# A change to a kernel

A Trainium2 kernel in raw Bass. Each change is traced through the code before it is run; then its result is given, and at the end why.

## The inputs

From the reference program:

~~~python
kernel_name = 'mk_conv_preact_d2_conv_nchw256_r4_b4fd0d'
~~~

The reference program's inputs, by name, type and shape:

~~~text
x: float32 [8, 64, 24, 24]
L0_conv_w_off: float32 [128, 64, 3, 3]
L0_conv_gamma: float32 [64]
L0_conv_beta: float32 [64]
L0_conv_w_pw: float32 [64, 64]
L1_conv_w1: float32 [8, 64]
L1_conv_b1: float32 [8]
L1_conv_w2: float32 [64, 8]
L1_conv_b2: float32 [64]
~~~

## The kernel

This version passes the check below. Parts that the changes do not touch are left out, as marked.

~~~python
import concourse.bass as bass
from concourse import mybir
from contextlib import ExitStack
def deform_conv_then_covariance_attention(nc, x, w_off, gamma, beta, w_pw, w1, b1, w2, b2, out):
    f32 = mybir.dt.float32
    i32 = mybir.dt.int32
    u32 = mybir.dt.uint32
    ALU = mybir.AluOpType
    ACT = mybir.ActivationFunctionType
    AXX = mybir.AxisListType.X
    MAX = bass.bass_isa.ReduceOp.max
    P = 128
    B, C, H, W = x.shape
    HID = w1.shape[0]
    T = B // 2
    PIX = H * W
    HH = H // 2
    Q = HH * W
    GR = W + 4
    GN = GR * GR
    GW = GR * (GR + 1)
    MR, MC = HH + 2, W + 2
    PAIRS = HH + 1
    PC = 2 * W
    CA = (PAIRS + 1) // 2
    BANK = 512
    F0 = BANK - CA * PC
    TP = Q // 3
    MAGIC = 1.5 * 2.0 ** 23
    ITERS = 5
    G2 = B // 2
    OUT_GROUPS = ((0, 3), (3, B))
    OUT_SPLIT = 5
    EPS = 1e-5
    ONE_BITS = 0x3F800000
# ... lines 36 to 38 left out
    w_off_rows = w_off.rearrange("(c par) i kh kw -> par c (i kh kw)", par=2)
    ctx = ExitStack()
    with ctx:
        def sb(name, shape, dt=f32):
            return ctx.enter_context(nc.sbuf_tensor(name, shape, dt))
        def sem(name):
            return ctx.enter_context(nc.semaphore(name))
        xp_ = sb("x_pairs", [P, T, PIX])
        xh = sb("x_halves", [P, B, Q])
        gmap = sb("gmap", [P, B, GW])
        gcol = sb("gmap_columns", [P, 2, GW])
        hmap = sb("hmap", [P, B, MR, MC])
        wn = sb("w_off_natural", [P, C * 9])
        wk = sb("w_off_tap_major", [P, 9, C])
        wt = sb("w_off_taps", [P, 6, P])
        wpn = sb("w_pw_natural", [P, P])
        wpt = sb("w_pw_blocks", [P, P])
        w1n = sb("w1_natural", [HID, 2, C])
        w1t = sb("w1_t", [P, HID])
        w2n = sb("w2_natural", [P, HID])
        w2t = sb("w2_t", [HID, P])
        gb = sb("gamma_beta", [P, 2])
        b1s = sb("b1_col", [HID, 1])
        b2s = sb("b2_col", [P, 1])
        ident = sb("ident", [P, P])
        pairm = sb("mean_of_group_pair", [P, P])
        paird = sb("deviation_from_pair", [P, P])
        halfm = sb("mean_of_halves", [P, P])
        halfd = sb("deviation_from_halves", [P, P])
        quadm = sb("mean_of_group_halves", [P, P])
        quadd = sb("deviation_from_group_halves", [P, P])
        ones = sb("ones", [P, P])
        id64 = sb("ident_per_image", [P, C])
        id15 = sb("ident_times_1_5", [P, C])
        eps = sb("eps", [P, 1])
        neg1 = sb("minus_one", [P, 1])
        iotaq = sb("position", [P, B, Q])
        iotag = sb("map_coordinate", [P, GR])
        f_row0 = sb("offset_row_base", [P, 1])
        chan = sb("channel", [P, 1])
        rowcol0 = sb("first_row_col", [P, 2])
        st1 = sb("gn1_stats", [P, T, 2, 6])
        mv1 = sb("gn1_mean_var", [P, T, 2])
        g1 = sb("gn1_group", [P, 2, T, 2])
        v1 = sb("gn1_var", [P, T])
        r1 = sb("gn1_rstd", [P, T])
        nb1 = sb("gn1_shift", [P, T])
        off = sb("offsets", [P, B, Q, 2])
        ab = sb("abs_offsets", [P, 2, 2, Q])
        pos = sb("positive_offsets", [P, 2, 2, Q])
# ... lines 89 to 129 left out
        YZ = sb("ns_y_z", [P, T, 2, C])
# ... lines 131 to 141 left out
        gmap_d = nc.dram_tensor("gmap_scratch", [B * C, GN], f32).ap()
        off_d = nc.dram_tensor("offset_scratch", [P * B * Q, 2], f32).ap()
        off_dv = off_d.rearrange("(p b q) k -> p b (q k)", p=P, b=B)
        ps = ctx.enter_context(nc.psum_tensor("ps", [P, 8, BANK], f32))
        psf = ps[:, 0:4, :].rearrange("p (u k) n -> p u (k n)", u=2)
        pstat = ps[:, 4, :]
        NS_HALF = ((0, T // 2), (T // 2, T))
        P_BANK, YZ_BANK = (0, 3), (1, 2)
        X1_BANK = (0, 1, 2, 3, 5, 6, 7, 0)
        X1_ACT = (0, 4, 5, 6)
        COV_BANK = (7, 3)
# ... lines 153 to 157 left out
        w_in = sem("w_off_in")
        small_in = sem("small_inputs_in")
        wpn_zero = sem("w_pw_zeroed")
        pool_steps = sem("pool_steps")
        dve_steps = sem("dve_steps")
        act_steps = sem("act_steps")
        consts = sem("constants_ready")
        maps_zero = sem("maps_zeroed")
        mats = sem("averaging_matrices_ready")
        wk_ok = sem("w_off_tap_major_ready")
        wtrans = sem("weights_transposed")
        wready = sem("weights_ready")
        gn1_mv = sem("gn1_mean_var_ready")
        gn1_ps = sem("gn1_group_in_psum")
        gn1_v = sem("gn1_var_ready")
        gn1_sd = sem("gn1_std_ready")
# ... lines 174 to 237 left out
        class Steps:
            def __init__(self, eng, s, base=0, carrier=None):
                self.eng, self.s, self.base, self.n, self.carrier = eng, s, base, 0, carrier
            def then(self, ins):
                self.n = self.n + 1
                ins.then_inc(self.s, 1)
            def wait(self):
                self.eng.wait_ge(self.s, self.base + self.n)
                if self.carrier is not None:
                    self.eng.sem_inc(self.carrier, 1)
            def link(self, ins):
                self.then(ins)
                self.wait()
        def interior(b, p0, r0, c0):
            return gmap[p0:p0 + C, b, 0:GN].rearrange("p (r k) -> p r k", k=GR)[:, r0:r0 + H, c0:c0 + W]
        def conv_window(image_map, first, pairs):
            win = image_map[:, first:first + 2 * GR * pairs].rearrange("p (m k) -> p m k", k=2 * GR)
            return win[:, :, 0:2 * (GR - 2)].rearrange("p m (a k) -> p m a k", a=2)[:, :, :, 0:W]
        def windows(ap, n, step):
            return bass.AP(ap.tensor, ap.offset, [list(ap.ap[0]), [step, n]] + [list(d) for d in ap.ap[1:]])
        def rows(ap):
            return ap.rearrange("p (r k) -> p r k", k=W)
        def rows3(ap):
            return ap.rearrange("p d (r k) -> p d r k", k=W)
        block = ctx.enter_context(nc.Block())
        @block.sync
        def _(sp):
            sp.dma_start(xp_[:, 0, :], x_pair[:, 0, :]).then_inc(x_in[0], 16)
            sp.dma_start(wn[C:P, :], w_off_rows[1]).then_inc(w_in, 16)
            for t in range(1, T):
                sp.dma_start(xp_[:, t, :], x_pair[:, t, :]).then_inc(x_in[t], 16)
            sp.wait_ge(wpn_zero, 1)
            for hh in range(2):
                half = slice(C * hh, C * hh + C)
                sp.dma_start(wpn[half, half], w_pw).then_inc(small_in, 16)
                sp.dma_start(w1n[:, hh, :], w1).then_inc(small_in, 16)
                sp.dma_start(w2n[half, :], w2).then_inc(small_in, 16)
                sp.dma_start(gb[half, 0:1], gamma.rearrange("(c k) -> c k", k=1)).then_inc(small_in, 16)
                sp.dma_start(gb[half, 1:2], beta.rearrange("(c k) -> c k", k=1)).then_inc(small_in, 16)
                sp.dma_start(b2s[half, :], b2.rearrange("(c k) -> c k", k=1)).then_inc(small_in, 16)
            sp.dma_start(b1s[:], b1.rearrange("(c k) -> c k", k=1)).then_inc(small_in, 16)
            def save_map(b):
                sp.dma_start(gmap_d[bass.ds(b * C, C), :], gmap[0:C, b, 0:GN]).then_inc(gmap_saved, 16)
            def save_offsets(b):
                sp.wait_ge(off_ok, b + 1)
                sp.dma_start(off_dv[:, b, :], off[:, b].rearrange("p q k -> p (q k)")).then_inc(off_saved, 16)
            sp.wait_ge(maps_zero, B + 1)
            for b in range(1, B):
                sp.wait_ge(gm_ok, b + 1)
                if b > 1:
                    sp.wait_ge(conv_ok, b - 1)
                for dst, src in ((gmap[C:P, b, 0:GN - GR], gmap[0:C, b, GR:GN]),
                                 (gcol[0:C, b % 2, 0:GN], gmap[0:C, b, 0:GN]),
                                 (gcol[C:P, b % 2, 0:GN - 1], gmap[0:C, b, 1:GN])):
                    sp.dma_start(dst, src).then_inc(maps_in[b % 2], 16)
                if b == 1:
                    save_map(0)
                else:
                    save_offsets(b - 2)
                save_map(b)
            for b in range(B - 2, B):
                save_offsets(b)
            for first, end in OUT_GROUPS:
                sp.wait_ge(yo_ok[0], min(end, OUT_SPLIT))
                if end > OUT_SPLIT:
                    sp.wait_ge(yo_ok[1], end - OUT_SPLIT)
                for hh in range(2):
                    sp.dma_start(out_half[hh][:, first:end, :],
                                 yo[C * hh:C * hh + C, first:end, :]).then_inc(out_done, 16)
            sp.wait_ge(gmap_saved, 16 * B)
            sp.wait_ge(off_saved, 16 * B)
            sp.wait_ge(out_done, 16 * 2 * len(OUT_GROUPS))
        @block.gpsimd
        def _(pool):
            steps = Steps(pool, pool_steps)
            steps.link(nc.gpsimd.memset(ident[:], 0.0))
            nc.gpsimd.affine_select(out=ident[:], in_=ident[:], compare_op=ALU.not_equal, fill=1.0, base=0,
                                    pattern=[[-1, P]], channel_multiplier=1).then_inc(consts, 1)
            for b in range(B):
                nc.gpsimd.memset(gmap[:, b, :], 0.0)
                nc.gpsimd.memset(hmap[:, b], 0.0).then_inc(maps_zero, 1)
            nc.gpsimd.memset(gcol[:], 0.0).then_inc(maps_zero, 1)
            whole = dict(allow_small_or_imprecise_dtypes=True)
            steps.link(nc.gpsimd.iota(iotaq[:], [[1, B * Q]], base=0, channel_multiplier=0, **whole))
            steps.link(nc.gpsimd.iota(iotag[:], [[1, GR]], base=-1, channel_multiplier=0, **whole))
            steps.link(nc.gpsimd.iota(f_row0[:], [[0, 1]], base=0, channel_multiplier=B * Q, **whole))
            steps.link(nc.gpsimd.iota(rowcol0[:, 1:2], [[0, 1]], base=1, channel_multiplier=0, **whole))
            for hh in range(2):
                half = slice(C * hh, C * hh + C)
                steps.link(nc.gpsimd.iota(chan[half], [[0, 1]], base=0, channel_multiplier=1, **whole))
                steps.link(nc.gpsimd.iota(rowcol0[half, 0:1], [[0, 1]], base=1 + HH * hh, channel_multiplier=0,
                                          **whole))
            pool.sem_inc(consts, 1)
            pool.wait_ge(conv_ok, B - 1)
            for hh in range(2):
                pool.dma_start(xh[C * hh:C * hh + C], x_half[hh]).then_inc(xh_in, 16)
            def gather(n):
                pool.wait_ge(rows_ok, n)
                if not isinstance(n, int):
                    pool.sem_inc(pool_held, 1)
                nc.gpsimd.indirect_dma_start(slo[:], None, off_d, bass.IndirectOffsetOnAxis(gidx[:, 0:1], 0)
                                             ).then_inc(slot_off_in, 16)
                nc.gpsimd.indirect_dma_start(slm[:].rearrange("p r k -> p (r k)"), None, gmap_d,
                                             bass.IndirectOffsetOnAxis(gidx[:, 1:2], 0)).then_inc(slot_map_in, 16)
            pool.wait_ge(gmap_saved, 16 * B)
            pool.wait_ge(off_saved, 16 * B)
            gather(1)
            pool.wait_ge(count_ok, 1)
            nc.gpsimd.partition_all_reduce(most[:], count[:], P, MAX).then_inc(most_ok, 1)
            pool.wait_ge(most_ok, 1)
            more = nc.gpsimd.value_load(most[0:1, :].bitcast(i32))
            with nc.gpsimd.If(more > ONE_BITS):
                pool.wait_ge(rounds_ok, 1)
                rounds = nc.gpsimd.value_load(mosti[0:1, :])
                with nc.gpsimd.Fori(0, rounds) as n:
                    gather(n + 2)
        @block.scalar
        def _(act):
            act.dma_start(wn[0:C, :], w_off_rows[0]).then_inc(w_in, 16)
            def gn1_std(g, t0, t1):
                act.wait_ge(gn1_v, g)
                nc.scalar.activation(v1[:, t0:t1], v1[:, t0:t1], ACT.Sqrt, bias=eps[:]).then_inc(gn1_sd, 1)
            def normalised(b):
                t, src = b // 2, slice(C * (b % 2), C * (b % 2) + C)
                full = xp_[src, t, :].rearrange("p (r k) -> p r k", k=W)
                return full, dict(func=ACT.Identity, bias=nb1[src, t:t + 1], scale=r1[src, t:t + 1])
            def fill_gmap(b):
                act.wait_ge(maps_zero, b + 1)
                full, gn = normalised(b)
                last = nc.scalar.activation(interior(b, 0, 2, 2), full, **gn)
                if b == 0:
                    last = nc.scalar.activation(interior(b, C, 1, 2), full, **gn)
                last.then_inc(gm_ok, 1)
            def fill_hmap(b):
                full, gn = normalised(b)
                nc.scalar.activation(hmap[0:C, b, 1:MR, 1:1 + W], full[:, 0:MR - 1, :], **gn)
                nc.scalar.activation(hmap[C:P, b, 0:MR - 1, 1:1 + W], full[:, HH - 1:H, :], **gn).then_inc(hm_ok, 1)
            def left_differences(b, par):
                act.wait_ge(dx_ok, b + 1)
                if b >= 2:
                    act.wait_ge(image_done, b)
                nc.scalar.copy(rows3(hrow[:, par]), windows(dx[:, par, 0:HH, 0:W], 3, MC - 1)).then_inc(left_ok, 1)
            def save_offsets(b, par):
                act.wait_ge(conv_ok, b + 1)
                flat = off[:, b].rearrange("p q k -> p (q k)")
                nc.scalar.copy(flat[0:C], psf[0:C, par, F0 + PC:F0 + PC + 2 * Q])
                nc.scalar.copy(flat[C:P], psf[C:P, par, F0:F0 + 2 * Q]).then_inc(off_ok, 1)
            def offset_parts(b, par):
                act.wait_ge(off_ok, b + 1)
                kq = off[:, b].rearrange("p q k -> p k q")
                if b >= 2:
                    act.wait_ge(across, 3 * (b - 2) + 1)
                nc.scalar.activation(pos[:, par], kq, ACT.Relu)
                if b >= 2:
                    act.wait_ge(across, 3 * (b - 2) + 3)
                nc.scalar.activation(ab[:, par], kq, ACT.Abs).then_inc(abs_ok, 1)
            gn1_std(1, 0, 1)
            act.wait_ge(gn1_ok, 1)
            for b in range(2):
                fill_gmap(b)
                fill_hmap(b)
            for b in range(B):
                if b == 0:
                    left_differences(0, 0)
                    gn1_std(2, 1, T)
                    act.wait_ge(gn1_ok, 2)
                    fill_gmap(2)
                save_offsets(b, b % 2)
# ... lines 406 to 410 left out
                if b + 2 < B:
                    fill_hmap(b + 2)
            act.wait_ge(wtrans, 2)
            nc.scalar.copy(wpt[:], ps[:, 7, 0:P])
            nc.scalar.copy(w1t[:], ps[:, 7, P:P + HID])
            nc.scalar.copy(w2t[:], ps[0:HID, 7, 2 * P:3 * P]).then_inc(wready, 1)
            act.wait_ge(image_done, B + 1)
            nc.scalar.activation(xr[:], far[:], ACT.Relu, bias=neg1[:]).then_inc(excess_ok, 1)
            act.wait_ge(excess_ok, 1)
            nc.scalar.activation(xr[:], xr[:], ACT.Sign, accum_out=count[:]).then_inc(count_ok, 1)
            act.wait_ge(bn_v, 1)
# ... lines 422 to 427 left out
            def copy_x1(b):
                act.wait_ge(x1_stats_ok, b + 1)
                nc.scalar.copy(x1[:, b], ps[:, X1_BANK[b], 0:Q]).then_inc(x1_early, 1)
            def gn2_std(g):
                half = slice(G2 * g, G2 * g + G2)
                act.wait_ge(gn2_vps, g + 1)
                nc.scalar.activation(q3[:, half], var3[:, half], ACT.Sqrt, bias=eps[:]).then_inc(gn2_sd, 1)
            def copy_transposed(b):
                act.wait_ge(xt_ps, b + 1)
                nc.scalar.copy(xt[:, b // 2, :, :, b % 2, :].rearrange("p a h c -> p (a h) c"),
                               ps[0:TP, 5 + b % 2, 0:3 * P].rearrange("p (a c) -> p a c", c=C)).then_inc(xt_ok, 1)
# ... lines 439 to 451 left out
            for k in range(ITERS - 2):
                act.wait_ge(yz_ps, 2 * k + 2)
                nc.scalar.copy(YZ[:, T // 2:T].rearrange("p t m c -> p (t m c)"),
                               ps[:, YZ_BANK[1], 0:T * C]).then_inc(yz_ok[1], 1)
            act.wait_ge(hid_ps, 1)
            nc.scalar.activation(hd[:], pstat[0:HID, 256:256 + B].rearrange("p (a n) -> p a n", a=2), ACT.Relu,
                                 bias=b1s[:]).then_inc(hid_ok, 1)
            act.wait_ge(att_ps, 1)
            nc.scalar.activation(att[:].rearrange("p (t par) -> p par t", par=2),
                                 pstat[:, 320:320 + B].rearrange("p (a n) -> p a n", a=2), ACT.Sigmoid,
                                 bias=b2s[:]).then_inc(att_ok, 1)
            act.wait_ge(out_scale_ok, 1)
            for b in range(OUT_SPLIT, B):
                nc.scalar.activation(yo[:, b, :], x1[:, b, :], ACT.Identity, bias=c1[:, b:b + 1],
                                     scale=s1[:, b:b + 1]).then_inc(yo_ok[1], 1)
        @block.tensor
        def _(pe):
            mm = nc.tensor.matmul
            def stay_busy(n, bank):
                for _ in range(n):
                    mm(ps[:, bank, 0:P], ident[:], ident[:], start=True, stop=True)
            def gn1_group(g, t0, t1):
                pe.wait_ge(gn1_mv, g)
                n = 2 * (t1 - t0)
                rhs = mv1[:, t0:t1, :].rearrange("p t k -> p (t k)")
                mm(pstat[:, 2 * t0:2 * t0 + n], pairm[:], rhs, start=True, stop=True)
                mm(pstat[:, 2 * T + 2 * t0:2 * T + 2 * t0 + n], paird[:], rhs, start=True,
                   stop=True).then_inc(gn1_ps, 1)
            pe.wait_ge(consts, 1)
            stay_busy(8, 7)
            pe.wait_ge(mats, 1)
            gn1_group(1, 0, 1)
            pe.wait_ge(wk_ok, 1)
            for k in range(4):
                nc.tensor.transpose(ps[:, 5, P * k:P * k + P], wk[:, 2 * k:2 * k + 2, :].rearrange("p k i -> p (k i)"),
                                    ident[:])
            for k in range(2):
                last = nc.tensor.transpose(ps[0:C, 6, P * k:P * k + P], wk[:, 7 + k, :], ident[:])
            last.then_inc(wtrans, 1)
            stay_busy(4, 7)
            def conv(b, par, copies=0, between=None):
                pe.wait_ge(gm_ok, b + 1)
                columns = between is None
                if columns:
                    pe.wait_ge(maps_in[par], 16 * 3 * copies)
                both, one = gmap[:, b], gmap[0:C, b]
                steps = [(wt[:, kx, :], both, 0, kx) for kx in range(3)]
                if columns:
                    steps += [(wt[:, 3, :], gcol[:, par], 2, 0)]
                else:
                    steps += [(wt[0:C, 3, :], one, 2, 0), (wt[0:C, 4, :], one, 2, 1)]
                steps += [(wt[0:C, 5, :], one, 2, 2)]
                for m0, m1, col in ((0, CA, F0), (CA, PAIRS, BANK)):
                    n = PC * (m1 - m0)
                    for k, (taps, image_map, ky, kx) in enumerate(steps):
                        last = mm(psf[:, par, col:col + n], taps,
                                  conv_window(image_map, ky * GR + kx + 2 + 2 * GR * m0, m1 - m0),
                                  start=(k == 0), stop=(k == len(steps) - 1))
                    if between is not None and m0 == 0:
                        between()
                last.then_inc(conv_ok, 1)
            pe.wait_ge(wready, 1)
            conv(0, 0, between=lambda: gn1_group(2, 1, T))
            conv(1, 1, copies=1)
            with nc.tensor.Fori(1, T) as t:
                for par in range(2):
                    pe.wait_ge(off_ok, 2 * t + par - 1)
                    conv(2 * t + par, par, copies=t + par)
            pe.wait_ge(small_in, 16 * 13)
            nc.tensor.transpose(ps[:, 7, 0:P], wpn[:], ident[:])
            nc.tensor.transpose(ps[:, 7, P:P + HID], w1n[:].rearrange("p a n -> p (a n)"), ident[0:HID, 0:HID])
            nc.tensor.transpose(ps[0:HID, 7, 2 * P:3 * P], w2n[:], ident[:]).then_inc(wtrans, 1)
            def start_x1(b):
                mm(ps[:, X1_BANK[b], 0:Q], ident[:], xh[:, b, :], start=True, stop=False)
            pe.wait_ge(xh_in, 32)
            pe.wait_ge(off_ok, B)
            for b in range(B - 2):
                start_x1(b)
            pe.wait_ge(wready, 2)
            pe.wait_ge(slot_map_in, 16)
            stay_busy(26, 7)
            pe.wait_ge(bn_mv, 1)
            mm(pstat[:, 32:34], halfm[:], mv2[:], start=True, stop=True)
            mm(pstat[:, 34:36], halfd[:], mv2[:], start=True, stop=True).then_inc(bn_ps, 1)
            stay_busy(15, 7)
            start_x1(B - 2)
            def pointwise(b):
                pe.wait_ge(xr_ok, b // 2 + 1)
                mm(ps[:, X1_BANK[b], 0:Q], wpt[:], xr[:, b, :], start=False, stop=True).then_inc(pw_ok, 1)
            def gn2_group(g):
                pe.wait_ge(gn2_mv, g + 1)
                rhs = mv3[:, G2 * g:G2 * g + G2, :].rearrange("p b k -> p (b k)")
                for k, mat in enumerate((quadm, quadd, halfm)):
                    at = 64 + 2 * B * k + 2 * G2 * g
                    last = mm(pstat[:, at:at + 2 * G2], mat[:], rhs, start=True, stop=True)
                last.then_inc(gn2_ps, 1)
            def gn2_var(g):
                pe.wait_ge(gn2_q, g + 1)
                half = slice(G2 * g, G2 * g + G2)
                mm(var3[:, half], quadm[:], q3[:, half], start=True, stop=True).then_inc(gn2_vps, 1)
            def transposes(b):
                pe.wait_ge(xn_ok, b + 1)
                if b >= 2:
                    pe.wait_ge(xt_ok, b - 1)
                else:
                    pe.wait_ge(x1_early, X1_ACT.index(X1_BANK.index(5 + b)) + 1)
                for k in range(3):
                    last = nc.tensor.transpose(ps[0:TP, 5 + b % 2, P * k:P * k + P],
                                               xn[:, b, TP * k:TP * k + TP], ident[:])
                last.then_inc(xt_ps, 1)
            def covariance(t):
                pe.wait_ge(xt_ok, 2 * t + 2)
                if t == T // 2:
                    pe.wait_ge(x1_late, X1_BANK.index(COV_BANK[1]))
                if t == 0:
                    pe.wait_ge(x1_early, X1_ACT.index(X1_BANK.index(7)) + 1)
                for k in range(3):
                    for hh in range(2):
                        m = xt[:, t, k, hh].rearrange("p a c -> p (a c)")
                        last = mm(pcov[t // (T // 2)][:, t % (T // 2)], m, m, start=(k == 0 and hh == 0), stop=(k == 2 and hh == 1))
                last.then_inc(cov_ps, 1)
# ... lines 573 to 591 left out
            def products(t0, t1, bank, left, right, width):
                for t in range(t0, t1):
                    for par in range(2):
                        h = slice(C * par, C * par + C)
                        last = mm(ps[h, bank, width * (t - t0):width * (t - t0 + 1)], left[h, t], right[h, t],
                                  start=True, stop=True)
                return last
            def vectors(col, left, right):
                for t in range(T):
                    for par in range(2):
                        h = slice(C * par, C * par + C)
                        last = mm(pstat[h, col + t:col + t + 1], left[h, t], right[h, t:t + 1], start=True, stop=True)
                last.then_inc(vec_ps, 1)
            Y, Z = YZ[:, :, 0], YZ[:, :, 1]
            both = YZ[:].rearrange("p t m c -> p t (m c)")
            def first_products(g):
                pe.wait_ge(y_ok, g + 1)
                products(*NS_HALF[g], P_BANK[g], Y, Y, C).then_inc(p_ps, 1)
# ... lines 610 to 633 left out
            mm(pstat[0:HID, 256:256 + B], w1t[:], vv[:].rearrange("p a n -> p (a n)"), start=True,
               stop=True).then_inc(hid_ps, 1)
            pe.wait_ge(hid_ok, 1)
            mm(pstat[:, 320:320 + B], w2t[:], hd[:].rearrange("p a n -> p (a n)"), start=True,
               stop=True).then_inc(att_ps, 1)
        @block.vector
        def _(dve):
            v = nc.vector
            steps = Steps(dve, dve_steps)
            link, then, wait = steps.link, steps.then, steps.wait
            v.memset(wpn[:], 0.0).then_inc(wpn_zero, 1)
            v.memset(eps[:], EPS)
            v.memset(vv[:], 0.0)
            v.memset(zero[:], 0.0)
            v.memset(neg1[:], -1.0).then_inc(image_done, 1)
            v.memset(ones[:], 1.0)
            dve.wait_ge(consts, 1)
            def over(m, k):
                g = m[:].rearrange("p (g k) -> p g k", k=k)
                return [g[:, :, j:j + 1].broadcast_to([P, P // k, k]) for j in range(k)]
            idh = ident[:].rearrange("p (h c) -> p h c", h=2)
            h0, h1 = (idh[:, j:j + 1, :].broadcast_to([P, 2, C]) for j in range(2))
            then(v.tensor_tensor(pairm[:].rearrange("p (g k) -> p g k", k=2), *over(ident, 2), ALU.add))
            then(v.tensor_tensor(halfm[:].rearrange("p (h c) -> p h c", h=2), h0, h1, ALU.add))
            link(v.tensor_tensor(id64[:], ident[:, 0:C], ident[:, C:P], ALU.add))
            link(v.tensor_tensor(quadm[:].rearrange("p (g k) -> p g k", k=2), *over(halfm, 2), ALU.add))
            then(v.tensor_scalar(pairm[:], pairm[:], 0.5, None, ALU.mult))
            then(v.tensor_scalar(halfm[:], halfm[:], 0.5, None, ALU.mult))
            then(v.tensor_scalar(id15[:], id64[:], 1.5, None, ALU.mult))
            wait()
            link(v.tensor_scalar(quadm[:], quadm[:], 0.25, None, ALU.mult))
            v.tensor_tensor(paird[:], ident[:], pairm[:], ALU.subtract)
            v.tensor_tensor(halfd[:], ident[:], halfm[:], ALU.subtract)
            v.tensor_tensor(quadd[:], ident[:], quadm[:], ALU.subtract).then_inc(mats, 1)
            def gn1_mean_var(t0, t1):
                for t in range(t0, t1):
                    dve.wait_ge(x_in[t], 16)
                    for k in range(2):
                        then(v.bn_stats(st1[:, t, k, :], xp_[:, t, Q * k:Q * k + Q]))
                wait()
                for t in range(t0, t1):
                    last = v.bn_aggr(mv1[:, t, :], st1[:, t].rearrange("p a n -> p (a n)"))
                last.then_inc(gn1_mv, 1)
            def gn1_scale(g, t0, t1):
                dve.wait_ge(gn1_ps, g)
                view = pstat[:, 0:4 * T].rearrange("p (m t k) -> p m t k", m=2, t=T)
                link(v.tensor_copy(g1[:, :, t0:t1, :], view[:, :, t0:t1, :]))
                dev = g1[:, 1, t0:t1, 0]
                link(v.tensor_tensor(v1[:, t0:t1], dev, dev, ALU.mult))
                v.tensor_tensor(v1[:, t0:t1], v1[:, t0:t1], g1[:, 0, t0:t1, 1], ALU.add).then_inc(gn1_v, 1)
                dve.wait_ge(gn1_sd, g)
                link(v.reciprocal(r1[:, t0:t1], v1[:, t0:t1]))
                v.scalar_tensor_tensor(nb1[:, t0:t1], g1[:, 0, t0:t1, 0], -1.0, r1[:, t0:t1], ALU.mult,
                                       ALU.mult).then_inc(gn1_ok, 1)
            gn1_mean_var(0, 1)
            dve.wait_ge(w_in, 32)
            taps = wn[:].rearrange("p (i ky kx) -> p kx ky i", ky=3, kx=3)
            v.tensor_copy(wk[:, 0:6].rearrange("p (kx ky) i -> p kx ky i", ky=2), taps[:, :, 0:2, :])
            v.tensor_copy(wk[:, 6:9], taps[:, :, 2, :]).then_inc(wk_ok, 1)
            gn1_scale(1, 0, 1)
            dve.wait_ge(wtrans, 1)
            v.tensor_copy(wt[:, 0:4, :].rearrange("p a n -> p (a n)"), ps[:, 5, 0:4 * P])
            v.tensor_copy(wt[0:C, 4:6, :].rearrange("p a n -> p (a n)"), ps[0:C, 6, 0:2 * P]).then_inc(wready, 1)
            gn1_mean_var(1, T)
            def differences(b, par):
                dve.wait_ge(hm_ok, b + 1)
                v.tensor_tensor(dx[:, par], hmap[:, b, :, 1:MC], hmap[:, b, :, 0:MC - 1],
                                ALU.subtract).then_inc(dx_ok, 1)
            def image_step(b, par, ahead=True, current=True, before=True):
                h, g = hrow[:, par], hrow[:, 1 - par]
                if ahead:
                    if before:
                        dve.wait_ge(along, 3 * b - 2)
                    differences(b + 1, 1 - par)
                if before:
                    dve.wait_ge(along, 3 * b)
                if current:
                    dve.wait_ge(left_ok, b + 1)
                    dve.wait_ge(abs_ok, b + 1)
                    v.tensor_tensor(far[:, b], ab[:, par, 0], ab[:, par, 1], ALU.max)
                if before:
                    v.copy_predicated(g[:, 0], pos[:, 1 - par, 0, :].bitcast(i32), g[:, 2]).then_inc(across, 1)
                if current:
                    right = windows(dx[:, par, 0:HH, 1:1 + W], 3, MC - 1)
                    v.copy_predicated(rows3(h), windows(rows(pos[:, par, 1, :]), 3, 0).bitcast(i32),
                                      right).then_inc(along, 1)
                if before:
                    dve.wait_ge(across, 3 * b - 2)
                    v.tensor_tensor(vd[:], g[:, 0], g[:, 1], ALU.subtract).then_inc(across, 1)
                if current:
                    dve.wait_ge(along, 3 * b + 1)
                    v.tensor_tensor(h, h, windows(off[:, b, :, 1], 3, 0), ALU.mult).then_inc(along, 1)
                if before:
                    dve.wait_ge(across, 3 * b - 1)
                    v.tensor_tensor(vd[:], vd[:], ab[:, 1 - par, 0], ALU.mult).then_inc(across, 1)
                    dve.wait_ge(across, 3 * b)
                    v.tensor_tensor(xd[:, b - 1], vd[:], g[:, 1], ALU.add).then_inc(image_done, 1)
                if current:
                    dve.wait_ge(along, 3 * b + 2)
                    v.tensor_tensor(rows3(h), rows3(h), windows(hmap[:, b, 0:HH, 1:1 + W], 3, MC),
                                    ALU.add).then_inc(along, 1)
            differences(0, 0)
            gn1_scale(2, 1, T)
            differences(1, 1)
            image_step(0, 0, ahead=False, before=False)
            with nc.vector.Fori(0, T - 1) as t:
                for k in range(2):
                    image_step(2 * t + 1 + k, 1 - k)
            image_step(B - 1, 1, ahead=False)
            image_step(B, 0, ahead=False, current=False)
            dve.wait_ge(image_done, B + 1)
# ... lines 745 to 748 left out
            at, row, col, img, rr = (sl[:, j:j + 1] for j in range(5))
            def find_slot(steps):
                link, then = steps.link, steps.then
                for dst, by, mark in ((row, W, then), (img, Q, link)):
                    mark(v.tensor_scalar(dst, at, 1.0 / by, 0.5 / by - 0.5, ALU.mult, ALU.add))
                for dst, mark in ((row, then), (img, link)):
                    mark(v.tensor_scalar(dst, dst, MAGIC, MAGIC, ALU.add, ALU.subtract))
                v.tensor_tensor(gidx[:, 0:1], at, f_row0[:], ALU.add)
                v.scalar_tensor_tensor(gidx[:, 1:2], img, float(C), chan[:], ALU.mult, ALU.add).then_inc(rows_ok, 1)
                then(v.tensor_scalar(maskf, iotaf, at, None, ALU.is_equal))
                then(v.scalar_tensor_tensor(slr[:, 0:1], img, -float(HH), row, ALU.mult, ALU.add))
                link(v.scalar_tensor_tensor(slr[:, 1:2], row, -float(W), at, ALU.mult, ALU.add))
                link(v.tensor_tensor(slr[:], slr[:], rowcol0[:], ALU.add))
            def sample_slot(n, steps):
                link = steps.link
                dve.wait_ge(slot_off_in, 16 * n)
# ... lines 765 to 776 left out
                link(v.tensor_tensor(slrow[:], slrow[:], tent[:, 0, :], ALU.mult))
                link(v.reduce_sum(slval[:], slrow[:], AXX))
            def sampled_stats():
                for b in range(B):
                    last = v.bn_stats(st2[:, b, :], xd[:, b, :])
                return last
            dve.wait_ge(consts, 2)
            link(v.scalar_tensor_tensor(yo[:].rearrange("p b q -> p (b q)"), farf, 1.0, iotaf, ALU.is_gt, ALU.mult,
                                        accum_out=at))
            link(v.tensor_scalar(at, at, float(B * Q - 1), None, ALU.min))
            find_slot(steps)
            link(v.copy_predicated(xdf, maskf.bitcast(i32), zero[:].broadcast_to([P, B * Q])))
            then(sampled_stats())
# ... lines 790 to 793 left out
            with v.If(more > ONE_BITS):
# ... lines 795 to 797 left out
                with v.Fori(0, rounds) as n:
                    PER = 23
# ... lines 800 to 819 left out
            def put_slot(b0, b1):
                v.copy_predicated(xd[:, b0:b1].rearrange("p b q -> p (b q)"),
                                  mask[:, b0:b1].rearrange("p b q -> p (b q)").bitcast(i32),
                                  slval[:].broadcast_to([P, (b1 - b0) * Q])).then_inc(slot_put, 1)
# ... lines 824 to 834 left out
            def x1_stats(b):
                dve.wait_ge(pw_ok, b + 1)
                v.bn_stats(st3[:, b, :], ps[:, X1_BANK[b], 0:Q]).then_inc(x1_stats_ok, 1)
            def gn2_mean_var(g):
                dve.wait_ge(x1_stats_ok, G2 * g + G2)
                for b in range(G2 * g, G2 * g + G2):
                    last = v.bn_aggr(mv3[:, b], st3[:, b])
                last.then_inc(gn2_mv, 1)
            def gn2_second(g):
                half = slice(G2 * g, G2 * g + G2)
                dve.wait_ge(gn2_ps, g + 1)
                link(v.tensor_copy(g3[:, :, half, :], stat3[:, :, half, :]))
                link(v.tensor_tensor(q3[:, half], g3[:, 1, half, 0], g3[:, 1, half, 0], ALU.mult))
                v.tensor_tensor(q3[:, half], q3[:, half], mv3[:, half, 1], ALU.add).then_inc(gn2_q, 1)
# ... lines 849 to 861 left out
            def copy_x1(b):
                v.tensor_copy(x1[:, b], ps[:, X1_BANK[b], 0:Q]).then_inc(x1_late, 1)
# ... lines 864 to 902 left out
            def of_product(out, half, plus):
                t0, t1 = NS_HALF[half]
                prod = ps[:, P_BANK[half], 0:(t1 - t0) * C].rearrange("p (t c) -> p t c", c=C)
                return v.scalar_tensor_tensor(out, prod, -0.5, plus, ALU.mult, ALU.add)
# ... lines 907 to 938 left out
_INS = ['x', 'L0_conv_w_off', 'L0_conv_gamma', 'L0_conv_beta', 'L0_conv_w_pw',
        'L1_conv_w1', 'L1_conv_b1', 'L1_conv_w2', 'L1_conv_b2']
_OUTS = [((8, 64, 24, 24), 'float32')]
def kernel(**inputs):
# ... lines 943 to 948 left out
    for name in _INS:
        a = _np.ascontiguousarray(inputs[name])
        arrays[f"in_{name}_dram"] = a
        args.append(nc.dram_tensor(f"in_{name}_dram", a.shape, _mybir.dt.from_np(a.dtype), kind="ExternalInput").ap())
    for i, (shape, dtype) in enumerate(_OUTS):
        dt = _mybir.dt.from_np(_np.dtype(dtype))
        args.append(nc.dram_tensor(f"out_{i}_dram", shape, dt, kind="ExternalOutput").ap())
# ... lines 956 to 959 left out
~~~

## The check

Each version is built for the chip and then run in the instruction-level simulator with its race detector on. The run must end, and the outputs must be finite and agree with the reference within bounds. A version can fail by a data race, a semaphore race, a deadlock, NaN or inf, wrong values, a read of memory that it has not written, or a refusal by the build. The simulator fills memory that was never written with NaN and refuses most reads of bytes that still belong to an earlier tile. The race detector takes semaphore waits and drains, with what follows from them, as order. Queue order serves between TensorE's matmuls and transposes, except in the row-tile case below; on another engine it does not order a compute instruction's write after an earlier compute instruction's read, whatever the distance. It also counts as data races, when nothing orders them, two engines on one PSUM bank and 32-partition quadrant, reads included; two matmuls from different row tiles of one tiling mode into one bank and quadrant; and two Pool instructions in which different Q7 cores both read or both write the same 16 partitions, the cores being counted from each operand's start partition. A wait on an engine's compute instruction covers its earlier compute instructions. Most reads of SBUF or PSUM bytes last written under another tensor's name are refused, padding included.

## Change 1, to the kernel above

~~~diff
--- before.py
+++ after.py
@@ -49,7 +49,6 @@
         gcol = sb("gmap_columns", [P, 2, GW])
         hmap = sb("hmap", [P, B, MR, MC])
         wn = sb("w_off_natural", [P, C * 9])
-        wk = sb("w_off_tap_major", [P, 9, C])
         wt = sb("w_off_taps", [P, 6, P])
         wpn = sb("w_pw_natural", [P, P])
         wpt = sb("w_pw_blocks", [P, P])
@@ -61,8 +60,10 @@
         b1s = sb("b1_col", [HID, 1])
         b2s = sb("b2_col", [P, 1])
         ident = sb("ident", [P, P])
+        lane = sb("lane", [P, 2, 32])
+        lanet = sb("lane_of_partition", [P, 2, 32])
+        halves = sb("one_half", [P, 32])
         pairm = sb("mean_of_group_pair", [P, P])
-        paird = sb("deviation_from_pair", [P, P])
         halfm = sb("mean_of_halves", [P, P])
         halfd = sb("deviation_from_halves", [P, P])
         quadm = sb("mean_of_group_halves", [P, P])
@@ -79,7 +80,7 @@
         rowcol0 = sb("first_row_col", [P, 2])
         st1 = sb("gn1_stats", [P, T, 2, 6])
         mv1 = sb("gn1_mean_var", [P, T, 2])
-        g1 = sb("gn1_group", [P, 2, T, 2])
+        dev1 = sb("gn1_deviation", [P, T])
         v1 = sb("gn1_var", [P, T])
         r1 = sb("gn1_rstd", [P, T])
         nb1 = sb("gn1_shift", [P, T])
@@ -164,7 +165,6 @@
         consts = sem("constants_ready")
         maps_zero = sem("maps_zeroed")
         mats = sem("averaging_matrices_ready")
-        wk_ok = sem("w_off_tap_major_ready")
         wtrans = sem("weights_transposed")
         wready = sem("weights_ready")
         gn1_mv = sem("gn1_mean_var_ready")
@@ -263,11 +263,9 @@
         @block.sync
         def _(sp):
             sp.dma_start(xp_[:, 0, :], x_pair[:, 0, :]).then_inc(x_in[0], 16)
-            sp.dma_start(wn[C:P, :], w_off_rows[1]).then_inc(w_in, 16)
             for t in range(1, T):
                 sp.dma_start(xp_[:, t, :], x_pair[:, t, :]).then_inc(x_in[t], 16)
-            sp.wait_ge(wpn_zero, 1)
-            for hh in range(2):
+            def small_inputs(hh):
                 half = slice(C * hh, C * hh + C)
                 sp.dma_start(wpn[half, half], w_pw).then_inc(small_in, 16)
                 sp.dma_start(w1n[:, hh, :], w1).then_inc(small_in, 16)
@@ -275,13 +273,15 @@
                 sp.dma_start(gb[half, 0:1], gamma.rearrange("(c k) -> c k", k=1)).then_inc(small_in, 16)
                 sp.dma_start(gb[half, 1:2], beta.rearrange("(c k) -> c k", k=1)).then_inc(small_in, 16)
                 sp.dma_start(b2s[half, :], b2.rearrange("(c k) -> c k", k=1)).then_inc(small_in, 16)
-            sp.dma_start(b1s[:], b1.rearrange("(c k) -> c k", k=1)).then_inc(small_in, 16)
+                if hh == 1:
+                    sp.dma_start(b1s[:], b1.rearrange("(c k) -> c k", k=1)).then_inc(small_in, 16)
             def save_map(b):
                 sp.dma_start(gmap_d[bass.ds(b * C, C), :], gmap[0:C, b, 0:GN]).then_inc(gmap_saved, 16)
             def save_offsets(b):
                 sp.wait_ge(off_ok, b + 1)
                 sp.dma_start(off_dv[:, b, :], off[:, b].rearrange("p q k -> p (q k)")).then_inc(off_saved, 16)
-            sp.wait_ge(maps_zero, B + 1)
+            sp.wait_ge(wpn_zero, 1)
+            small_inputs(0)
             for b in range(1, B):
                 sp.wait_ge(gm_ok, b + 1)
                 if b > 1:
@@ -295,6 +295,8 @@
                 else:
                     save_offsets(b - 2)
                 save_map(b)
+                if b == 3:
+                    small_inputs(1)
             for b in range(B - 2, B):
                 save_offsets(b)
             for first, end in OUT_GROUPS:
@@ -310,13 +312,11 @@
         @block.gpsimd
         def _(pool):
             steps = Steps(pool, pool_steps)
-            steps.link(nc.gpsimd.memset(ident[:], 0.0))
-            nc.gpsimd.affine_select(out=ident[:], in_=ident[:], compare_op=ALU.not_equal, fill=1.0, base=0,
-                                    pattern=[[-1, P]], channel_multiplier=1).then_inc(consts, 1)
-            for b in range(B):
-                nc.gpsimd.memset(gmap[:, b, :], 0.0)
-                nc.gpsimd.memset(hmap[:, b], 0.0).then_inc(maps_zero, 1)
-            nc.gpsimd.memset(gcol[:], 0.0).then_inc(maps_zero, 1)
+            nc.gpsimd.memset(gmap[:, :, 0:2 * GR + 2], 0.0).then_inc(maps_zero, 1)
+            nc.gpsimd.memset(gmap[:, :, (H + 1) * GR + 2:GW], 0.0).then_inc(maps_zero, 1)
+            nc.gpsimd.memset(windows(gmap[:, :, 3 * GR - 2:3 * GR + 2], H - 1, GR), 0.0).then_inc(maps_zero, 1)
+            nc.gpsimd.memset(hmap[:, :, 0:MR:MR - 1, :], 0.0).then_inc(maps_zero, 1)
+            nc.gpsimd.memset(hmap[:, :, 1:MR - 1, 0:MC:MC - 1], 0.0).then_inc(maps_zero, 1)
             whole = dict(allow_small_or_imprecise_dtypes=True)
             steps.link(nc.gpsimd.iota(iotaq[:], [[1, B * Q]], base=0, channel_multiplier=0, **whole))
             steps.link(nc.gpsimd.iota(iotag[:], [[1, GR]], base=-1, channel_multiplier=0, **whole))
@@ -353,7 +353,8 @@
                     gather(n + 2)
         @block.scalar
         def _(act):
-            act.dma_start(wn[0:C, :], w_off_rows[0]).then_inc(w_in, 16)
+            for par in range(2):
+                act.dma_start(wn[C * par:C * par + C, :], w_off_rows[par]).then_inc(w_in, 16)
             def gn1_std(g, t0, t1):
                 act.wait_ge(gn1_v, g)
                 nc.scalar.activation(v1[:, t0:t1], v1[:, t0:t1], ACT.Sqrt, bias=eps[:]).then_inc(gn1_sd, 1)
@@ -362,7 +363,8 @@
                 full = xp_[src, t, :].rearrange("p (r k) -> p r k", k=W)
                 return full, dict(func=ACT.Identity, bias=nb1[src, t:t + 1], scale=r1[src, t:t + 1])
             def fill_gmap(b):
-                act.wait_ge(maps_zero, b + 1)
+                if b == 0:
+                    act.wait_ge(maps_zero, 5)
                 full, gn = normalised(b)
                 last = nc.scalar.activation(interior(b, 0, 2, 2), full, **gn)
                 if b == 0:
@@ -393,9 +395,12 @@
                 nc.scalar.activation(ab[:, par], kq, ACT.Abs).then_inc(abs_ok, 1)
             gn1_std(1, 0, 1)
             act.wait_ge(gn1_ok, 1)
-            for b in range(2):
-                fill_gmap(b)
-                fill_hmap(b)
+            fill_gmap(0)
+            act.wait_ge(wtrans, 1)
+            nc.scalar.copy(wt[0:C, 4:6, :].rearrange("p a n -> p (a n)"), ps[0:C, 6, 0:2 * P]).then_inc(wready, 1)
+            fill_hmap(0)
+            fill_gmap(1)
+            fill_hmap(1)
             for b in range(B):
                 if b == 0:
                     left_differences(0, 0)
@@ -474,21 +479,23 @@
                 pe.wait_ge(gn1_mv, g)
                 n = 2 * (t1 - t0)
                 rhs = mv1[:, t0:t1, :].rearrange("p t k -> p (t k)")
-                mm(pstat[:, 2 * t0:2 * t0 + n], pairm[:], rhs, start=True, stop=True)
-                mm(pstat[:, 2 * T + 2 * t0:2 * T + 2 * t0 + n], paird[:], rhs, start=True,
-                   stop=True).then_inc(gn1_ps, 1)
+                mm(pstat[:, 2 * t0:2 * t0 + n], pairm[:], rhs, start=True, stop=True).then_inc(gn1_ps, 1)
             pe.wait_ge(consts, 1)
-            stay_busy(8, 7)
+            stay_busy(4, 7)
             pe.wait_ge(mats, 1)
             gn1_group(1, 0, 1)
-            pe.wait_ge(wk_ok, 1)
-            for k in range(4):
-                nc.tensor.transpose(ps[:, 5, P * k:P * k + P], wk[:, 2 * k:2 * k + 2, :].rearrange("p k i -> p (k i)"),
-                                    ident[:])
-            for k in range(2):
-                last = nc.tensor.transpose(ps[0:C, 6, P * k:P * k + P], wk[:, 7 + k, :], ident[:])
+            pe.wait_ge(w_in, 32)
+            taps = wn[:].rearrange("p (i k) -> p k i", k=9)
+            def tap_to(rows, bank, at, k):
+                return mm(ps[rows, bank, P * at:P * at + P], taps[:, k, :], ident[:], start=True, stop=True)
+            lower, upper = slice(0, C), slice(C, P)
+            for at, (first, second) in enumerate(((0, 3), (1, 4), (2, 5), (6, 7))):
+                tap_to(lower, 5, at, first)
+                tap_to(upper, 5, at, second)
+            tap_to(lower, 6, 0, 7)
+            last = tap_to(lower, 6, 1, 8)
             last.then_inc(wtrans, 1)
-            stay_busy(4, 7)
+            stay_busy(8, 7)
             def conv(b, par, copies=0, between=None):
                 pe.wait_ge(gm_ok, b + 1)
                 columns = between is None
@@ -510,7 +517,7 @@
                     if between is not None and m0 == 0:
                         between()
                 last.then_inc(conv_ok, 1)
-            pe.wait_ge(wready, 1)
+            pe.wait_ge(wready, 2)
             conv(0, 0, between=lambda: gn1_group(2, 1, T))
             conv(1, 1, copies=1)
             with nc.tensor.Fori(1, T) as t:
@@ -527,7 +534,7 @@
             pe.wait_ge(off_ok, B)
             for b in range(B - 2):
                 start_x1(b)
-            pe.wait_ge(wready, 2)
+            pe.wait_ge(wready, 3)
             pe.wait_ge(slot_map_in, 16)
             stay_busy(26, 7)
             pe.wait_ge(bn_mv, 1)
@@ -641,30 +648,47 @@
             v = nc.vector
             steps = Steps(dve, dve_steps)
             link, then, wait = steps.link, steps.then, steps.wait
+            for j in range(32):
+                v.memset(lane[:, 0, j:j + 1], float(j))
+            for j in range(16):
+                last = v.memset(lane[:, 1, 2 * j:2 * j + 2], float(j))
+            then(last)
+            v.memset(halves[:], 0.5)
+            v.memset(ident[:], 0.0)
+            then(v.memset(pairm[:], 0.0))
+            wait()
+            for k in range(2):
+                last = v.transpose(lanet[:, k], lane[:, k])
+            link(last)
+            for q in range(0, P, 32):
+                blk = slice(q, q + 32)
+                last = v.tensor_tensor(ident[blk, blk], lane[blk, 0], lanet[blk, 0], ALU.is_equal)
+            last.then_inc(consts, 1)
+            for q in range(0, P, 32):
+                blk = slice(q, q + 32)
+                last = v.scalar_tensor_tensor(pairm[blk, blk], lane[blk, 1], lanet[blk, 1, 0:1], halves[blk],
+                                              ALU.is_equal, ALU.mult)
+            last.then_inc(mats, 1)
             v.memset(wpn[:], 0.0).then_inc(wpn_zero, 1)
-            v.memset(eps[:], EPS)
+            v.memset(eps[:], EPS).then_inc(consts, 1)
             v.memset(vv[:], 0.0)
             v.memset(zero[:], 0.0)
             v.memset(neg1[:], -1.0).then_inc(image_done, 1)
             v.memset(ones[:], 1.0)
-            dve.wait_ge(consts, 1)
             def over(m, k):
                 g = m[:].rearrange("p (g k) -> p g k", k=k)
                 return [g[:, :, j:j + 1].broadcast_to([P, P // k, k]) for j in range(k)]
-            idh = ident[:].rearrange("p (h c) -> p h c", h=2)
-            h0, h1 = (idh[:, j:j + 1, :].broadcast_to([P, 2, C]) for j in range(2))
-            then(v.tensor_tensor(pairm[:].rearrange("p (g k) -> p g k", k=2), *over(ident, 2), ALU.add))
-            then(v.tensor_tensor(halfm[:].rearrange("p (h c) -> p h c", h=2), h0, h1, ALU.add))
-            link(v.tensor_tensor(id64[:], ident[:, 0:C], ident[:, C:P], ALU.add))
-            link(v.tensor_tensor(quadm[:].rearrange("p (g k) -> p g k", k=2), *over(halfm, 2), ALU.add))
-            then(v.tensor_scalar(pairm[:], pairm[:], 0.5, None, ALU.mult))
-            then(v.tensor_scalar(halfm[:], halfm[:], 0.5, None, ALU.mult))
-            then(v.tensor_scalar(id15[:], id64[:], 1.5, None, ALU.mult))
-            wait()
-            link(v.tensor_scalar(quadm[:], quadm[:], 0.25, None, ALU.mult))
-            v.tensor_tensor(paird[:], ident[:], pairm[:], ALU.subtract)
-            v.tensor_tensor(halfd[:], ident[:], halfm[:], ALU.subtract)
-            v.tensor_tensor(quadd[:], ident[:], quadm[:], ALU.subtract).then_inc(mats, 1)
+            def late_constants():
+                idh = ident[:].rearrange("p (h c) -> p h c", h=2)
+                h0, h1 = (idh[:, j:j + 1, :].broadcast_to([P, 2, C]) for j in range(2))
+                then(v.tensor_tensor(halfm[:].rearrange("p (h c) -> p h c", h=2), h0, h1, ALU.add))
+                link(v.tensor_tensor(id64[:], ident[:, 0:C], ident[:, C:P], ALU.add))
+                link(v.tensor_tensor(quadm[:].rearrange("p (g k) -> p g k", k=2), *over(halfm, 2), ALU.add))
+                then(v.tensor_scalar(halfm[:], halfm[:], 0.5, None, ALU.mult))
+                then(v.tensor_scalar(id15[:], id64[:], 1.5, None, ALU.mult))
+                link(v.tensor_scalar(quadm[:], quadm[:], 0.25, None, ALU.mult))
+                v.tensor_tensor(halfd[:], ident[:], halfm[:], ALU.subtract)
+                then(v.tensor_tensor(quadd[:], ident[:], quadm[:], ALU.subtract))
             def gn1_mean_var(t0, t1):
                 for t in range(t0, t1):
                     dve.wait_ge(x_in[t], 16)
@@ -676,24 +700,19 @@
                 last.then_inc(gn1_mv, 1)
             def gn1_scale(g, t0, t1):
                 dve.wait_ge(gn1_ps, g)
-                view = pstat[:, 0:4 * T].rearrange("p (m t k) -> p m t k", m=2, t=T)
-                link(v.tensor_copy(g1[:, :, t0:t1, :], view[:, :, t0:t1, :]))
-                dev = g1[:, 1, t0:t1, 0]
-                link(v.tensor_tensor(v1[:, t0:t1], dev, dev, ALU.mult))
-                v.tensor_tensor(v1[:, t0:t1], v1[:, t0:t1], g1[:, 0, t0:t1, 1], ALU.add).then_inc(gn1_v, 1)
+                view = pstat[:, 0:2 * T].rearrange("p (t k) -> p t k", t=T)[:, t0:t1, :]
+                dev = dev1[:, t0:t1]
+                link(v.tensor_tensor(dev, mv1[:, t0:t1, 0], view[:, :, 0], ALU.subtract))
+                link(v.tensor_tensor(dev, dev, dev, ALU.mult))
+                v.tensor_tensor(v1[:, t0:t1], dev, view[:, :, 1], ALU.add).then_inc(gn1_v, 1)
                 dve.wait_ge(gn1_sd, g)
                 link(v.reciprocal(r1[:, t0:t1], v1[:, t0:t1]))
-                v.scalar_tensor_tensor(nb1[:, t0:t1], g1[:, 0, t0:t1, 0], -1.0, r1[:, t0:t1], ALU.mult,
+                v.scalar_tensor_tensor(nb1[:, t0:t1], view[:, :, 0], -1.0, r1[:, t0:t1], ALU.mult,
                                        ALU.mult).then_inc(gn1_ok, 1)
             gn1_mean_var(0, 1)
-            dve.wait_ge(w_in, 32)
-            taps = wn[:].rearrange("p (i ky kx) -> p kx ky i", ky=3, kx=3)
-            v.tensor_copy(wk[:, 0:6].rearrange("p (kx ky) i -> p kx ky i", ky=2), taps[:, :, 0:2, :])
-            v.tensor_copy(wk[:, 6:9], taps[:, :, 2, :]).then_inc(wk_ok, 1)
             gn1_scale(1, 0, 1)
             dve.wait_ge(wtrans, 1)
-            v.tensor_copy(wt[:, 0:4, :].rearrange("p a n -> p (a n)"), ps[:, 5, 0:4 * P])
-            v.tensor_copy(wt[0:C, 4:6, :].rearrange("p a n -> p (a n)"), ps[0:C, 6, 0:2 * P]).then_inc(wready, 1)
+            v.tensor_copy(wt[:, 0:4, :].rearrange("p a n -> p (a n)"), ps[:, 5, 0:4 * P]).then_inc(wready, 1)
             gn1_mean_var(1, T)
             def differences(b, par):
                 dve.wait_ge(hm_ok, b + 1)
@@ -735,6 +754,7 @@
             differences(0, 0)
             gn1_scale(2, 1, T)
             differences(1, 1)
+            late_constants()
             image_step(0, 0, ahead=False, before=False)
             with nc.vector.Fori(0, T - 1) as t:
                 for k in range(2):
@@ -780,7 +800,7 @@
                 for b in range(B):
                     last = v.bn_stats(st2[:, b, :], xd[:, b, :])
                 return last
-            dve.wait_ge(consts, 2)
+            dve.wait_ge(consts, 3)
             link(v.scalar_tensor_tensor(yo[:].rearrange("p b q -> p (b q)"), farf, 1.0, iotaf, ALU.is_gt, ALU.mult,
                                         accum_out=at))
             link(v.tensor_scalar(at, at, float(B * Q - 1), None, ALU.min))
~~~

### Trace

1. Inventory in diff order, with H=W=24, HH=12, T=4, B=8, C=64, GR=28, GN=784, GW=812, MR=14, MC=26, PAIRS=13 and CA=7.
   - Tensors: `wk`, `paird` and `g1` go; `lane`, `lanet`, `halves` and `dev1` come.
   - Semaphore `wk_ok` goes.
   - sync: the second `wn` load leaves; the small inputs split into `small_inputs(0)` and `small_inputs(1)` (the latter at b == 3); the `maps_zero` wait goes.
   - gpsimd: the `ident` build and the `gcol` memset go; five border memsets replace the full ones.
   - scalar: both `wn` loads; one `maps_zero` wait of 5; a copy of bank 6 into `wt` slots 4 and 5, incrementing `wready`.
   - tensor: one GN1 matmul; tap matmuls straight from `wn` into banks 5 and 6; `wready` waits become 2 and 3.
   - vector: builds `ident` and `pairm`, increments `consts` twice; `late_constants`; GN1 reads PSUM directly; the last `consts` wait becomes 3.

2. Does the border zeroing leave NaN in `gmap`? The memsets cover 0..57, 702..811, and four elements at 82+28k for k=0..22 (82..85, a middle 390..393, last 698..701). What remains is rows 2..24, columns 2..25. Lower half: `interior(b, 0, 2, 2)` writes rows 2..25 there. Upper half, b=0: `interior(b, C, 1, 2)` writes rows 1..24. Upper half, b>=1: the DMA writes 0..755, and 756..811 is zero. No hole is left.

3. `gcol` has no memset now. The DMAs write 0..783 in the lower half and 0..782 in the upper. The window with ky=2, kx=0 starts at 58; for m0=7 it starts at 450, its last pair is at 730, and its second row ends at 730+26+23=779. Every element read was written by a DMA that `maps_in` covers.

4. `hmap`: rows 0 and 13 are zeroed whole, and columns 0 and 25 of rows 1..12. The two activations write rows 1..13 (lower) and 0..12 (upper), columns 1..24. The union is complete. The memsets do not overlap and all start at partition 0, so each Q7 core keeps its own partitions.

5. Do the DMAs on sync still follow the zeroing? Sync waits `gm_ok` at b+1, and the scalar engine increments it only after `act.wait_ge(maps_zero, 5)`. All five increments come from Pool and five is their total. Order closed.

6. Is the `ident` construction right? `lane[:, 0]` holds j on every partition; the 32×32 block transpose makes `lanet[p, 0, :]` p mod 32. `is_equal` on the four diagonal blocks gives the identity over a zeroed `ident`. `lane[:, 1]` holds j//2, so `pairm` gets 0.5 on pairs. Both SBUF inputs and the pointer scalar start in the same quadrant, as the Trainium skill asks on its VectorE page. Before the transposes, `wait()` covers the memsets, and `link(last)` covers both transposes. Values are sound.

7. Tap matmuls: `taps[:, k, :]` is [128, 64] as stationary operand, so the product with `ident` is a transpose onto 64 partitions. Old slot kx held taps kx and 3+kx; new pairs (0,3), (1,4), (2,5), (6,7) match, then 7 and 8 in bank 6. Lower and upper outputs share the full row tile and occupy different quadrants, and each matmul has `start=True, stop=True`, so `start=True` clears no group that is still open. `pe.wait_ge(w_in, 32)` covers both loads.

8. Banks: DVE reads bank 5 and the scalar engine bank 6 after `wtrans` 1, while PE fills bank 7 and later banks 0..3. Banks 5 and 6 are next written after `off_ok` 8. No collision there.

9. `wready` now has two sources, DVE once and scalar once, and PE waits for 2. The third comes after `wtrans` 2, which PE issues after that wait. The increments before the wait are exactly two, so it is unambiguous.

10. GN1: `dev` is own mean minus pair mean, its square plus the mean variance is as before. Each instruction has at most one PSUM input. `nb1` now reads bank 4 late; `gn1_group(2, 1, T)` waits `gn1_mv` 2, incremented after that read on DVE, and a wait covers earlier instructions. `late_constants` reads `ident` after `gn1_ps`, which descends from `mats`; its internal reads have `link` waits. `small_in` still totals 13 loads.

11. Now `consts`. Before, both increments came from Pool: `affine_select`, then `pool.sem_inc(consts, 1)`. Now there are three: DVE after the last `ident` block, DVE after `eps`, and the same `pool.sem_inc`. DVE's final `wait_ge(consts, 3)` needs all three and is unambiguous. PE, however, still has `pe.wait_ge(consts, 1)` before `stay_busy(4, 7)`, which reads `ident`.

12. Is Pool's increment ordered after DVE's first? Pool's block up to it holds five memsets, the iotas and waits on `pool_steps` only; its first wait on another engine, `pool.wait_ge(conv_ok, B - 1)`, comes after the increment. DVE meanwhile runs 48 `lane` memsets, more memsets, two transposes and the `is_equal` blocks, with no wait on Pool. The engines are independent, so either may reach the semaphore first.

13. Run by hand: if DVE is first, the value is 1 and PE starts with `ident` complete. If Pool is first, the value is also 1 and PE multiplies an `ident` that may be half written. Does `mats` repair this? `pe.wait_ge(mats, 1)` follows the four matmuls, so it does not guard them. Even on the lucky schedule Pool's increment has no order against PE's wait: PE's wait of 1 can be met by different increments.

14. Rest: deadlock was sought around `wtrans`. Scalar waits for it after `fill_gmap(0)`; PE reaches it needing only `gn1_mv` 1, `mats` and `w_in`. No cycle. Lines left out (center, kernel, parts of `sample_slot`) do not bear on `consts` on Pool or PE.

15. Weighing: maps, weights, statistics and banks close. The fault is the shared `consts` count, whose ambiguity exists on every schedule; the unordered read of `ident` by PE is its consequence only when Pool wins. The forecast is a report of a semaphore race at PE's first wait.

Verdict before the run: it fails with a semaphore race (chance of passing: 6 in 100).

### Result

The version failed with a semaphore race.

~~~text
SemaphoreRace: Pool (I-161) increments semaphore 111:constants_ready from 2 to 3 and is not ordered after PE (I-389)'s wait for it >= 1, which can be met by DVE (I-921) (incremented it to 1) and also by this update: on hardware the wait may pass after either.
~~~

## Trying a fix

Steps 12 and 13 found it. I-161 is Pool's `pool.sem_inc(consts, 1)`, I-921 DVE's first increment, I-389 PE's wait of 1. Pool's increment must follow the DVE increment which that wait counts; a Pool wait of 2 supplies this and keeps every count.

~~~diff
--- before.py
+++ after.py
@@ -328,4 +328,5 @@
                 steps.link(nc.gpsimd.iota(rowcol0[half, 0:1], [[0, 1]], base=1 + HH * hh, channel_multiplier=0,
                                           **whole))
+            pool.wait_ge(consts, 2)
             pool.sem_inc(consts, 1)
             pool.wait_ge(conv_ok, B - 1)
~~~

Only DVE can now raise `consts` to 1 and 2, and Pool's third increment follows both, so PE's wait of 1 always means a complete `ident`. DVE reaches the `eps` memset without waiting on Pool, so no cycle arises, and its final wait of 3 still covers the iotas. The remaining risk is a fault hidden behind the first report, in the tap matmuls or the new border memsets; the counts there close. Chance of passing: 87 in 100.

The patched version passed the check.

The pass confirms that ordering Pool's increment after DVE's two removes the race, and it shows no second fault. The patched version was not run on a chip. The patch cures the fault. Its wait of 2 also orders Pool after the `eps` memset, where a wait of 1 would follow `ident` alone and would be enough for PE's wait. A semaphore of its own for the iotas would also serve.

## Why change 1 failed

The check names a semaphore race as a failure. For a wait for at least a count, an increment that it did not count is safe when ordered after the wait, or after the increments that the wait counted; Pool's was ordered after neither. In the passing kernel both increments came from Pool, with the `pool_steps` waits of the iotas between `affine_select` and the second.

On a chip (not run), Pool arriving first would let PE read an unfinished `ident`. By the printed lines the damage stops there: those matmuls go to bank 7, which the weight transposes overwrite before scalar copies it, and every later use of `ident` on PE follows `pe.wait_ge(mats, 1)`.

The trace in hindsight. The forecast was right. Steps 11 to 13 decided it, and they hold: the value 1 does not say which engine raised it. Step 14 is false in "needing only `gn1_mv` 1, `mats` and `w_in`": PE also needs `consts` 1 there, though no cycle follows. The same step says that the left-out lines do not bear on `consts`, which the printed code cannot show. The read of a half-written `ident` in step 13 is real when Pool is first; the patched version lacks it, since Pool waits for both DVE increments before its own. The failing run stopped at this race and left the closed doubts on maps, banks and statistics open; the patched version, which keeps those lines, passed the check.

To carry over. When a change moves one producer of a shared semaphore to another engine, list every increment of that semaphore and check whether an unrelated one, ordered neither after each wait nor after the increments that the wait counts, could meet the wait's threshold.
